# A change to a kernel

A Trainium2 kernel in raw Bass. Each change is traced through the code before it is run; then its result is given, and at the end why.

## The inputs

From the reference program:

~~~python
kernel_name = 'mk_seq_postln_d1_jaxref_r8_047b36'
_drawn_inputs = setup_inputs
def setup_inputs(seed: int=0):
    np.random.seed(seed)
    _w = jnp.asarray
    def _L0_attn_setup():
        import jax, jax.numpy as jnp
        import numpy as np
        B, T, C = (4, 256, 128)
        NH = 16
        HS = C // NH
        key = jax.random.key(seed)
        k1, k2, k3, k4, k5 = jax.random.split(key, 5)
        s_in = 1.0 / np.sqrt(C)
        x = jax.random.normal(k1, (B, T, C), dtype=jnp.float32)
        w_attn = jax.random.normal(k2, (C, 3 * C), dtype=jnp.float32) * s_in
        b_attn = jnp.zeros((3 * C,), dtype=jnp.float32)
        w_proj = jax.random.normal(k3, (C, C), dtype=jnp.float32) * s_in
        b_proj = jnp.zeros((C,), dtype=jnp.float32)
        return {'x': x, 'w_attn': w_attn, 'b_attn': b_attn, 'w_proj': w_proj, 'b_proj': b_proj}
    _L0_attn_in = _L0_attn_setup()
    def _L0_ffn_setup():
        import jax, jax.numpy as jnp
        import numpy as np
        DIM = 128
        def _reference_tuple_inner(x, W_r, W_k, W_v, mu_r, mu_k):
            B, T, C = x.shape
            x_prev = jnp.concatenate([jnp.zeros((B, 1, C), x.dtype), x[:, :-1, :]], axis=1)
            xr = mu_r * x + (1.0 - mu_r) * x_prev
            xk = mu_k * x + (1.0 - mu_k) * x_prev
            r = jax.nn.sigmoid(jnp.einsum('btc,dc->btd', xr, W_r))
            k = jnp.einsum('btc,dc->btd', xk, W_k)
            k_act = jnp.square(jax.nn.relu(k))
            out = r * jnp.einsum('btc,dc->btd', k_act, W_v)
            new_state = x[:, -1, :]
            return (out, new_state)
        key = jax.random.key(seed)
        ks = jax.random.split(key, 6)
        B, T, C = (8, 256, DIM)
        x = jax.random.normal(ks[0], (B, T, C), dtype=jnp.float32)
        s = 1.0 / np.sqrt(C)
        W_r = jax.random.uniform(ks[1], (C, C), jnp.float32, -s, s)
        W_k = jax.random.uniform(ks[2], (C, C), jnp.float32, -s, s)
        W_v = jax.random.uniform(ks[3], (C, C), jnp.float32, -s, s)
        mu_r = jax.random.uniform(ks[4], (C,), jnp.float32)
        mu_k = jax.random.uniform(ks[5], (C,), jnp.float32)
        return {'x': x, 'W_r': W_r, 'W_k': W_k, 'W_v': W_v, 'mu_r': mu_r, 'mu_k': mu_k}
    _L0_ffn_in = _L0_ffn_setup()
    _d = {'L0_attn_x': _L0_attn_in['x'], 'L0_attn_w_attn': _L0_attn_in['w_attn'], 'L0_attn_b_attn': _L0_attn_in['b_attn'], 'L0_attn_w_proj': _L0_attn_in['w_proj'], 'L0_attn_b_proj': _L0_attn_in['b_proj'], 'L0_ffn_W_r': _L0_ffn_in['W_r'], 'L0_ffn_W_k': _L0_ffn_in['W_k'], 'L0_ffn_W_v': _L0_ffn_in['W_v'], 'L0_ffn_mu_r': _L0_ffn_in['mu_r'], 'L0_ffn_mu_k': _L0_ffn_in['mu_k']}
    _x0 = _d['L0_attn_x']
    _d['L0_attn_x'] = jax.random.normal(jax.random.fold_in(jax.random.key(seed), 1), (8, 512, 128), dtype=_x0.dtype)
    del _x0
    return _d
def setup_inputs(seed=0):
    import zlib
    import numpy as np
    out = dict(_drawn_inputs(seed))
    spreads = {'L0_attn_b_attn': (0.0, 0.1), 'L0_attn_b_proj': (0.0, 0.1)}
    factors = {'L0_ffn_W_r': 3.02, 'L0_ffn_mu_r': 6.064}
    for name, (base, spread) in spreads.items():
        noise = np.random.default_rng([zlib.crc32(name.encode()), seed]).standard_normal(out[name].shape)
        drawn = base * np.exp(spread * noise) if base else spread * noise
        out[name] = jnp.asarray(drawn.astype(out[name].dtype))
    for name, factor in factors.items():
        out[name] = (out[name] * factor).astype(out[name].dtype)
    return out
~~~

## The kernel

This version passes the check below. Parts that the changes do not touch are left out, as marked.

~~~python
from contextlib import ExitStack
import concourse.bass as bass
from concourse import mybir
F32 = mybir.dt.float32
BF16 = mybir.dt.bfloat16
U32 = mybir.dt.uint32
ALU = mybir.AluOpType
ACT = mybir.ActivationFunctionType
P = 128
NB, T, C = 8, 512, 128
NH = 16
HD = C // NH
NT = T // P
# ... lines 14 to 17 left out
Q_PARTS = (0, 0, 0, 1, 1, 2)
K_PARTS = (0, 1, 2, 0, 1, 0)
BANDS = 8
MAX_BAND, MAX_STEP = len(Q_PARTS), 32
SIDES = 2
STACKED = NH // SIDES
HALFROWS = P // SIDES
GROUPS = 4
BATCHES = GROUPS // 2
BLK = 64
NBLK = T // BLK
VW = 32
EX_TILES = ((0,), (7, 1), (6, 2), (5, 3), (4,))
MX_TILES = ((7,), (6, 0), (5, 1), (4, 2), (3,))
UNITS = SIDES * len(EX_TILES)
STEPS = GROUPS * UNITS
# ... lines 34 to 57 stand in the diff
TABLES = {"PE": (PE_AT, PE_END), "ACT": (ACT_AT, ACT_END), "DVE": (DVE_AT, DVE_END), "POOL": (POOL_AT, POOL_END)}
GROUP_AT = {"parts": 1, "turn": 2}
SHARED = tuple(PE_AT)
AHEAD_OF_ALL = ("xT", "xT2", "q", "k", "v", "wT", "bp")
def due(engine, name, n):
    at, end = TABLES[engine]
    last = NB - 2 if at[name] > STEPS else NB - 1
    if name in end and n == last * STEPS + end[name]:
        return last
    s, rest = divmod(n - at[name], STEPS)
    first, last = (0, last - 1) if name in end else (1, last)
    return s if rest == 0 and first <= s <= last else None
# ... lines 70 to 77 left out
SHARED_USES = shared_uses()
def wait(eng, sem, value):
    if value > 0:
        eng.wait_ge(sem, value)
def block_kernel(nc, x, w_attn, b_attn, w_proj, b_proj, W_r, W_k, W_v, mu_r, mu_k, out):
    with ExitStack() as ctx:
        def sb(name, shape, dt=F32):
            return ctx.enter_context(nc.sbuf_tensor(name, shape, dt))
        def sem(name):
            return ctx.enter_context(nc.semaphore(name))
# ... lines 88 to 91 left out
        behind_b = sb("behind_b", [P, 2, BLK], BF16)
        idle = sb("idle", [P, T], BF16)
# ... lines 94 to 105 stand in the diff
        b_v_wide = sb("b_v_wide", [P, P])
        b_o = sb("b_o", [P, C])
        b_out = sb("b_out", [P, C])
        mu = [sb(f"mu{i}", [P, 1]) for i in range(2)]
# ... lines 110 to 113 left out
        x_res = [sb(f"x_res{i}", [P, NT, C]) for i in range(2)]
        xT = sb("xT", [P, T])
        q_part = sb("q_part", [P, 3, T], BF16)
        k_part = sb("k_part", [P, 3, T], BF16)
        q_full = sb("q_full", [P, T])
        k_full = sb("k_full", [P, T])
        q_rest = sb("q_rest", [P, T])
        k_rest = sb("k_rest", [P, T])
        q_st = [sb(f"q_st{i}", [P, STACKED, T], BF16) for i in range(2)]
# ... lines 123 to 135 stand in the diff
        mv = [sb(f"mv{i}", [P, NT, 2]) for i in range(2)]
        halves = [sb(f"halves{i}", [P, NT, 2]) for i in range(2)]
# ... lines 138 to 155 left out
        ex_ps = [bank_of(f"ex_ps{i}") for i in range(EX_BANKS)]
        pv_ps = bank_of("pv_ps")
# ... lines 158 to 170 stand in the diff
        m_hi, m_parts, m_turned = sem("m_hi"), sem("m_parts"), sem("m_turned")
        pv_done, y_turned, rden_done = sem("pv_done"), sem("y_turned"), sem("rden_done")
        yn_done, yn_turned = sem("yn_done"), sem("yn_turned")
        sh_full, sh_read = sem("sh_full"), sem("sh_read")
        head_full = {name: sem(f"{name}_full") for name in AHEAD_OF_ALL}
        head_read = {name: sem(f"{name}_read") for name in AHEAD_OF_ALL}
        high = [sem("q_high"), sem("k_high")]
        mid = [sem("q_mid"), sem("k_mid")]
        low = [sem("q_low"), sem("k_low")]
        rested = [sem("q_rested"), sem("k_rested")]
        xres_ready = sem("xres_ready")
# ... lines 182 to 186 left out
        apart_ready = [sem("apart_ready1"), sem("apart_ready2")]
        apart_sq_ready = [sem("apart_sq_ready1"), sem("apart_sq_ready2")]
# ... lines 189 to 196 stand in the diff
        kact_half, r_half, gate_half = sem("kact_half"), sem("r_half"), sem("gate_half")
        kv_half, gated_half, h2_half = sem("kv_half"), sem("gated_half"), sem("h2_half")
        x_d = x.rearrange("b (t p) c -> b p t c", p=P)
# ... lines 200 to 205 stand in the diff
            return 4 * (g % 2) + 2 * (g // 2) + ab
        def side_rows(s):
            return slice(s * HALFROWS, (s + 1) * HALFROWS)
        def half_rows(ab):
            return slice(ab * BLK, (ab + 1) * BLK)
# ... lines 211 to 222 left out
        def wait_full(eng, name, b):
            if b == 0 and name in AHEAD_OF_ALL:
                wait(eng, head_full[name], 1)
                return head_ps[name], head_read[name]
            wait(eng, sh_full, SHARED_USES[b, name])
            return sh_ps, sh_read
        def wait_read(eng, name, b):
            if b == 0 and name in AHEAD_OF_ALL:
                wait(eng, head_read[name], 1)
                if name == "xT":
                    wait(eng, head_read["xT2"], 1)
            else:
                wait(eng, sh_read, SHARED_USES[b, name])
        LAST = NB - 1
# ... lines 237 to 244 left out
        def in_bank(t):
            return slice(t * P % HALF, t * P % HALF + P)
        def load_bias(eng, i, bias):
            natural = b_attn[i * C:(i + 1) * C].rearrange("(s j d a) -> s d j a", s=SIDES, d=HD, a=1)
# ... lines 249 to 259 stand in the diff
            for band, band_part in enumerate((Q_PARTS, K_PARTS)[which]):
                if band_part == part:
                    eng.dma_start(st[band::BANDS, :, :], part_of[:, part, :]).then_inc(sem_of, 16)
        block = ctx.enter_context(nc.Block())
        @block.sync
        def _(sp):
            def stack_maxima(b, g):
                wait(sp, m_turned, b * GROUPS + g + 1)
                turned = m_turn[g % 2]
                for ab in range(2):
                    rows = q_st[b % 2][MAX_BAND::MAX_STEP, slot_of(g, ab), :].rearrange("r (i e q) -> r i e q", e=2, q=32)
                    for e in range(2):
                        first = (2 * ab + e) * 32
                        sp.dma_start(rows[:, :, e, :], turned[first:first + 32, :]
                                     ).then_inc(rows_stacked[g % 2], 16)
            def load_residual(b):
                wait(sp, x1_done, (b - 1) * NT)
                sp.dma_start(x_res[b % 2][:, :, :], x_d[b]).then_inc(xres_loaded[b % 2], 16)
            def store(b):
# ... lines 279 to 305 stand in the diff
                    for part in range(2):
                        for which in range(2):
                            stack(sp, which, part, b + 1)
# ... lines 309 to 315 left out
                if b + 2 < NB:
                    wait_read(sp, "xT", b)
# ... lines 318 to 322 left out
            for half in range(2):
                tiles = half_tiles(half)
                sp.wait_ge(o_done, LAST * NT + tiles.stop)
                sp.dma_start(out_d[LAST][:, tiles.start:tiles.stop, :], o_sb[:, tiles.start:tiles.stop, :]
                             ).then_inc(stored, 16)
            sp.wait_ge(stored, 16 * (NB + 1))
        @block.tensor
        def _(pe):
            mm = pe.matmul
# ... lines 332 to 337 stand in the diff
                ps, full = bank(name, b)
                for t in range(NT):
                    last = pe.transpose(ps[:, t * P:(t + 1) * P], src(t), ident[:, :])
                last.then_inc(full, 1)
            def x_transposed(b):
                wait(pe, xin_loaded[b % 2], (b // 2 + 1) * 16)
                transpose4("xT", b, lambda t: x_in[b % 2][:, t, :])
# ... lines 345 to 355 stand in the diff
                ps, full = bank("v", b)
                for j in range(NBLK):
                    for ab in range(2):
                        last = mm(ps[half_rows(ab), j * BLK:(j + 1) * BLK], xT[:, j * BLK:(j + 1) * BLK],
                                  w_v[:, :, ab, :], start=True, stop=True)
                last.then_inc(full, 1)
            def maxima(m):
# ... lines 363 to 371 stand in the diff
                    n = (i + 1) * BLK
                    for ab in range(2):
                        slot = slot_of(g, ab)
                        last = mm(ps[half_rows(ab), at:at + n], q_st[par][side_rows(s), slot, i * BLK:(i + 1) * BLK],
                                  k_st[par][side_rows(s), slot, 0:n], start=True, stop=True)
                    at += n
                last.then_inc(mx_full, 1)
# ... lines 379 to 457 left out
            for half, name in enumerate(("xT", "xT2")):
                for t in half_tiles(half):
                    last = pe.transpose(head_ps[name][:, in_bank(t)], x_in[0][:, t, :], ident[:, :])
                last.then_inc(head_full[name], 1)
            idle_products(IDLE[1], mx_ps[0])
            pe.wait_ge(consts_v, 3)
# ... lines 464 to 468 left out
            for m in range(WT_AT):
                maxima(m)
            pe.wait_ge(w_loaded, 64)
            ps, full = bank("wT", 0)
# ... lines 473 to 489 stand in the diff
                    logits(n)
                    while issued < min(MAXIMA, n + LEAD + 1 + AHEAD.get(n % STEPS, 0)):
                        maxima(issued)
                        issued += 1
                for at, parts in PV_AT.items():
                    B, rest = divmod(n - at, UNITS * 2)
# ... lines 496 to 543 left out
        def _(act):
            def copy(name, b, dst, cols=T):
                ps, read = wait_full(act, name, b)
                act.activation(dst, ps[:, 0:cols], ACT.Copy).then_inc(read, 1)
# ... lines 548 to 556 left out
                               ).then_inc(exp_done, 1)
# ... lines 558 to 572 stand in the diff
                for ab in range(2):
                    dst = vals[b % 2][half_rows(ab), :, :, ab * HD:(ab + 1) * HD].rearrange("p n j d -> p j n d")
                    src = ps[half_rows(ab), :].rearrange("p (j n d) -> p j n d", j=NBLK, d=HD)
                    last = act.activation(dst, src, ACT.Copy)
                last.then_inc(read, 1)
            def x1_columns(b):
                if b > 0:
# ... lines 580 to 585 stand in the diff
                for t in tiles:
                    act.activation(x1[:, t, :], h1[:, t, :], ACT.Identity, scale=rstd[0][:, t:t + 1],
                                   bias=shift[0][:, t:t + 1]).then_inc(x1_done, 1)
            def rectify(b):
                ps, read = wait_full(act, "kT", b)
# ... lines 591 to 615 stand in the diff
                if (b := due("ACT", "xT", n)) is not None:
                    copy("xT", b, xT[:, :])
# ... lines 618 to 627 stand in the diff
                    attention_normed(b, (2, 3))
                if (b := due("ACT", "x1T", n)) is not None:
                    x1_columns(b)
                if (b := due("ACT", "kT", n)) is not None:
# ... lines 632 to 637 stand in the diff
                               ).then_inc(x1T_copied, 1)
# ... lines 639 to 647 left out
        def _(dve):
            def reduce_maxima(m):
# ... lines 650 to 662 left out
                last.then_inc(mx_read, 1)
            def maxima_turned(G):
                wait(dve, m_parts, G + 1)
                wait(dve, rows_stacked[G % 2], G // 2 * ROW_DMAS)
# ... lines 667 to 673 stand in the diff
                                         op0=ALU.add, op1=ALU.subtract).then_inc(read, 1)
            def first_mids(i):
                name, part, rest = (("q", q_part, q_rest), ("k", k_part, k_rest))[i]
                wait_read(dve, name, 0)
                dve.tensor_copy(part[:, 1, :], rest[:, :]).then_inc(mid[i], 1)
            def first_lows(i):
                part, rest = ((q_part, q_rest), (k_part, k_rest))[i]
                dve.wait_ge(mid[i], 1)
                dve.tensor_tensor(part[:, 2, :], rest[:, :], part[:, 1, :], ALU.subtract).then_inc(low[i], 1)
# ... lines 683 to 686 left out
            def shares(B):
                wait(dve, y_turned, B + 1)
                wait(dve, yn_done, B - 1)
                dve.reciprocal(rden[B % 2][:, :, :], y_rows[B % 2][:, :, 2 * HD:2 * HD + 2]).then_inc(rden_done, 1)
            def attention_turned(b):
                wait(dve, yn_done, (b + 1) * BATCHES)
                if b > 0:
                    wait_full(dve, "proj", b - 1)
                dve.transpose(ynT[:, :], yn_rows[:, :, :, :].rearrange("p k h e -> p (k h e)")).then_inc(yn_turned, 1)
            def statistics(i, b, src, tiles):
# ... lines 697 to 731 stand in the diff
            for i in range(2):
                first_lows(i)
            for half in range(2):
                last = dve.tensor_copy(ident_b[half_rows(half), :], ident[half_rows(half), half * BLK:(half + 1) * BLK])
# ... lines 736 to 750 stand in the diff
                if rest == 0 and 1 <= G <= NB * GROUPS:
# ... lines 752 to 758 left out
                if (b := due("DVE", "Y1", n)) is not None:
                    sums_turned(b * BATCHES + 1)
                if (b := due("DVE", "Y1b", n)) is not None:
# ... lines 762 to 775 stand in the diff
                    ffn_statistics(b, (2, 3))
# ... lines 777 to 779 left out
            wait_full(dve, "proj", LAST - 1)
            for half in range(2):
                here = slice(half * T // 64, (half + 1) * T // 64)
                dve.transpose(y[:, here, :].rearrange("p k e -> p (k e)"), pv_ps[:, half_cols(half)]).then_inc(y_half, 1)
                dve.wait_ge(y_half, half + 1)
                dve.reciprocal(rden_last[:, here, :], y[:, here, 2 * HD:2 * HD + 2]).then_inc(rden_half, 1)
# ... lines 786 to 807 left out
            for half in range(2):
                tiles = half_tiles(half)
                dve.wait_ge(proj_half, half + 1)
                dve.tensor_tensor(h1[:, tiles.start:tiles.stop, :],
                                  proj_ps[half][:, 0:HALF].rearrange("p (t c) -> p t c", c=C),
                                  x_res[LAST % 2][:, tiles.start:tiles.stop, :], ALU.add).then_inc(h1_half, 1)
# ... lines 814 to 816 left out
            for half in range(2):
                cols = half_cols(half)
                dve.wait_ge(relu_half, half + 1)
                dve.tensor_tensor(kact[:, cols], relu[:, cols], relu[:, cols], ALU.mult).then_inc(kact_half, 1)
            for half in range(2):
                tiles = half_tiles(half)
# ... lines 823 to 833 stand in the diff
                half_normed(1, half, h2, o_sb, o_done)
        @block.gpsimd
        def _(pool):
            def parts(G):
                wait(pool, mx_read, (G + 1) * UNITS)
# ... lines 839 to 844 left out
            def rests(i, b):
                full, part, rest = ((q_full, q_part, q_rest), (k_full, k_part, k_rest))[i]
# ... lines 847 to 852 stand in the diff
                pool.tensor_tensor(part[:, 2, :], rest[:, :], part[:, 1, :], ALU.subtract).then_inc(low[i], 1)
# ... lines 854 to 861 stand in the diff
                wait(pool, yn_turned, B // BATCHES)
                pool.tensor_tensor(yn_rows[:, :, B % BATCHES, :].rearrange("p k (a d) -> p k a d", d=HD),
                                   y[:, :, 0:2 * HD].rearrange("p k (a d) -> p k a d", d=HD),
                                   rden[B % 2][:, :, :].unsqueeze(3).to_broadcast([P, T // 32, 2, HD]), ALU.mult
                                   ).then_inc(yn_done, 1)
            def deviations(i, b):
                even, odd = stats[i][:, :, 1:3], stats[i][:, :, 4:6]
                wait(pool, bn[i], b * NT + NT)
                wait(pool, (x1_done, o_done)[i], b * NT)
                pool.tensor_tensor(apart[i][:, :], even[:, :, 0], odd[:, :, 0], ALU.subtract).then_inc(apart_ready[i], 1)
                pool.tensor_tensor(halves[i][:, :, :], even, odd, ALU.add).then_inc(halves_ready[i], 1)
# ... lines 873 to 888 left out
                pool.tensor_tensor(shift[i][:, :], scaled[i][:, :, 0], rstd[i][:, :], ALU.mult
                                   ).then_inc(shift_ready[i], 1)
            def squares(b):
                wait_read(pool, "kT", b)
# ... lines 893 to 902 stand in the diff
                for t in range(NT):
                    pool.tensor_scalar(o_sb[:, t, :], h2[:, t, :], rstd[1][:, t:t + 1], shift[1][:, t:t + 1],
                                       ALU.mult, ALU.add).then_inc(o_done, 1)
            def ones_columns(par, before):
                for ab in range(2):
                    pool.memset(vals[par][half_rows(ab), :, :, 2 * HD + ab:2 * HD + ab + 1], 1.0).then_inc(consts_g, 1)
                    pool.wait_ge(consts_g, before + 1 + ab)
            pool.memset(ident[:, :], 0.0).then_inc(consts_g, 1)
            pool.wait_ge(consts_g, 1)
            pool.affine_select(out=ident[:, :], in_=ident[:, :], compare_op=ALU.not_equal, fill=1.0, base=0,
                               pattern=[[-1, P]], channel_multiplier=1).then_inc(consts_g, 1)
# ... lines 914 to 918 left out
            for ab in range(2):
                here = mask_wide[half_rows(ab), T - BLK:T]
# ... lines 921 to 925 left out
            for ab in range(2):
                here = behind[half_rows(ab), :, :]
# ... lines 928 to 946 stand in the diff
            pool.wait_ge(weights_mixed, 2)
            wait_read(pool, "wT", 0)
            for k, (w, share) in enumerate(((1, mu[1]), (1, mu_rest[1]), (0, mu[0]), (0, mu_rest[0]))):
# ... lines 950 to 957 stand in the diff
                    parts(G - 1)
                if (b := due("POOL", "deviations2", n)) is not None:
                    deviations(1, b)
                if (b := due("POOL", "norm2", n)) is not None:
                    ffn_normed(b)
                if (b := due("POOL", "residual", n)) is not None:
                    residual_biased(b)
                for i, name in enumerate(("q", "k")):
# ... lines 966 to 977 stand in the diff
                    squares(b)
                if (b := due("POOL", "add2", n)) is not None:
                    ffn_added(b)
            for i in range(2):
                for half in range(2):
                    tiles = half_tiles(half)
                    here = slice(tiles.start, tiles.stop)
# ... lines 985 to 987 left out
                    pool.wait_ge(var_ready[i], LAST + half + 1)
# ... lines 989 to 1008 left out
~~~

## The check

Each version is built for the chip and then run in the instruction-level simulator with its race detector on. The run must end, and the outputs must be finite and agree with the reference within bounds. A version can fail by a data race, a semaphore race, a deadlock, NaN or inf, wrong values, a read of memory that it has not written, or a refusal by the build. The simulator fills memory that was never written with NaN and refuses most reads of bytes that still belong to an earlier tile. The race detector takes semaphore waits and drains, with what follows from them, as order. Queue order serves between TensorE's matmuls and transposes, except in the row-tile case below; on another engine it does not order a compute instruction's write after an earlier compute instruction's read, whatever the distance. It also counts as data races, when nothing orders them, two engines on one PSUM bank and 32-partition quadrant, reads included; two matmuls from different row tiles of one tiling mode into one bank and quadrant; and two Pool instructions in which different Q7 cores both read or both write the same 16 partitions, the cores being counted from each operand's start partition. A wait on an engine's compute instruction covers its earlier compute instructions. Most reads of SBUF or PSUM bytes last written under another tensor's name are refused, padding included.

## Change 1, to the kernel above

~~~diff
--- before.py
+++ after.py
@@ -34,24 +34,22 @@
 PV_ORDER = ((0, 0), (1, 1), (1, 7), (2, 2), (2, 6), (3, 3), (3, 5), (4, 4))
 LEAD = 20
 MX_BANKS, EX_BANKS = 3, 3
-IDLE = (5, 2, 16)
-WT_AT = 8
+IDLE = (7, 2, 16)
+WT_AT = 14
 AHEAD = {2: 1, 8: 2, 9: 2, 13: 1, 18: -1, 19: -2, 20: -2, 21: -2, 22: -1, 23: -1, 24: -2, 25: -2, 26: -2, 27: -2,
          36: 1, 37: 2, 38: 2, 39: -1}
 PV_AT = {0: (0,), 5: (1,), 7: (2, 3, 4), 8: (5,), 11: (6, 7)}
 PE_AT = {"xT": -40, "q": -37, "k": -35, "v": -25, "proj": 57, "x1T": 68, "kT": 74, "r": 76, "kv": 78}
-ACT_AT = {"xT": -40, "q": -37, "k": -35, "q_mid": -32, "k_mid": -31, "v": -25, "norm1": 67, "norm1b": 67, "x1T": 68,
-          "kT": 73, "r": 76}
-DVE_AT = {"Y0": 37, "Y0b": 39, "Y1": 51, "Y1b": 52, "ynT": 54, "add1": 57, "stats1": 60, "stats1b": 58, "gated": 80,
-          "stats2": 87, "stats2b": 85}
-POOL_AT = {"q_rest": -35, "k_rest": -33, "q_low": -29, "k_low": -28, "yn0": 33, "yn1": 54, "residual": 6,
-           "deviations1": 64, "squares": 71, "add2": 81, "deviations2": 95, "norm2": 98}
+ACT_AT = {"xT": -40, "q": -37, "k": -35, "v": -25, "proj": 57, "norm1": 67, "norm1b": 67, "x1T": 68,
+          "kT": 73, "r": 76, "kv": 79}
+DVE_AT = {"Y0": 37, "Y0b": 39, "Y1": 51, "Y1b": 52, "ynT": 54, "stats1": 62, "stats1b": 62, "stats2": 87, "stats2b": 85}
+POOL_AT = {"q_rest": -35, "k_rest": -33, "q_mid": -32, "k_mid": -31, "q_low": -29, "k_low": -28, "yn0": 33, "yn1": 54, "add1": 57, "residual": 6,
+           "deviations1": 65, "squares": 71, "gated": 80, "add2": 83, "deviations2": 95, "norm2": 98}
 BEHIND = 80
 PE_END = {"proj": 59, "x1T": 70, "kT": 72, "r": 75, "kv": 77}
-ACT_END = {"norm1": 69, "norm1b": 69, "x1T": 69, "kT": 72, "r": 75}
-DVE_END = {"Y0": 35, "Y0b": 40, "Y1": 51, "Y1b": 52, "ynT": 54, "add1": 59, "stats1": 60, "stats1b": 74, "gated": 81,
-           "stats2": 86, "stats2b": 82}
-POOL_END = {"yn0": 31, "yn1": 55, "residual": 6, "deviations1": 62, "squares": 76, "add2": 87, "deviations2": 88,
+ACT_END = {"proj": 59, "norm1": 69, "norm1b": 69, "x1T": 69, "kT": 72, "r": 75, "kv": 78}
+DVE_END = {"Y0": 35, "Y0b": 40, "Y1": 51, "Y1b": 52, "ynT": 54, "stats1": 62, "stats1b": 74, "stats2": 86, "stats2b": 82}
+POOL_END = {"yn0": 31, "yn1": 55, "add1": 59, "residual": 6, "deviations1": 76, "squares": 76, "gated": 81, "add2": 87, "deviations2": 88,
             "norm2": 93}
 PV_END = {1: (0,), 3: (1, 2), 6: (3,), 8: (4,), 9: (5, 6, 7)}
 PV_LAST = {22: (0,), 23: (1, 2), 24: (3, 4, 5), 27: (6, 7)}
@@ -94,12 +92,16 @@
         neg_one = sb("neg_one", [2 * NH, T], BF16)
         zero_b = sb("zero_b", [2 * NH, T], BF16)
         w_in = sb("w_in", [P, 3 * C])
+        w_q0 = sb("w_q0", [P, C])
+        w_k0 = sb("w_k0", [P, C])
         w_q = sb("w_q", [P, C])
         w_k = sb("w_k", [P, C])
         w_o = sb("w_o", [P, C])
         w_ffn = sb("w_ffn", [P, 3, C])
         w_ffnT = sb("w_ffnT", [P, 3, C])
         w_mix = sb("w_mix", [P, 5, C])
+        b_q0 = sb("b_q0", [P, 1])
+        b_k0 = sb("b_k0", [P, 1])
         b_q = sb("b_q", [P, 1])
         b_k = sb("b_k", [P, 1])
         b_v = sb("b_v", [P, 1])
@@ -123,13 +125,14 @@
         k_st = [sb(f"k_st{i}", [P, STACKED, T], BF16) for i in range(2)]
         vals = [sb(f"vals{i}", [P, STACKED, NBLK, VW]) for i in range(2)]
         ynT = sb("ynT", [P, T])
+        proj_sb = sb("proj_sb", [P, T])
         h1 = sb("h1", [P, NT, C])
         x1 = sb("x1", [P, NT, C])
         x1T = sb("x1T", [P, 1 + T])
         gate = sb("gate", [P, NT, C])
         relu = sb("relu", [P, T])
         kact = sb("kact", [P, T])
-        gated = sb("gated", [P, NT, C])
+        kv_sb = sb("kv_sb", [P, NT, C])
         h2 = sb("h2", [P, NT, C])
         o_sb = sb("o_sb", [P, NT, C])
         stats = [sb(f"stats{i}", [P, NT, 6]) for i in range(2)]
@@ -158,13 +161,15 @@
         sh_ps = bank_of("sh_ps")
         head_ps = dict(zip(AHEAD_OF_ALL, (sh_ps, mx_ps[1], ex_ps[0], ex_ps[1], pv_ps, ex_ps[2], sh_ps)))
         w_in_loaded, w_loaded = sem("w_in_loaded"), sem("w_loaded")
-        b_qk_loaded, vecs_loaded = sem("b_qk_loaded"), sem("vecs_loaded")
+        b_first_loaded, b_qk_loaded = sem("b_first_loaded"), sem("b_qk_loaded")
+        b_v_loaded, vecs_loaded = sem("b_v_loaded"), sem("vecs_loaded")
         xin_loaded = [sem(f"xin_loaded{i}") for i in range(2)]
         xres_loaded = [sem(f"xres_loaded{i}") for i in range(2)]
         consts_g, consts_v, idle_ready = sem("consts_g"), sem("consts_v"), sem("idle_ready")
         mask_ready, weights_mixed = sem("mask_ready"), sem("weights_mixed")
         ones_stacked = [sem(f"ones_stacked{i}") for i in range(2)]
         q_stacked, k_stacked = sem("q_stacked"), sem("k_stacked")
+        first_stacked = [sem(f"first_stacked{g}") for g in range(GROUPS)]
         rows_stacked = [sem(f"rows_stacked{i}") for i in range(2)]
         mx_full, mx_read = sem("mx_full"), sem("mx_read")
         ex_full, exp_done = sem("ex_full"), sem("exp_done")
@@ -189,8 +194,9 @@
         apart_eps_ready = [sem("apart_eps_ready1"), sem("apart_eps_ready2")]
         rstd_ready = [sem("rstd_ready1"), sem("rstd_ready2")]
         shift_ready = [sem("shift_ready1"), sem("shift_ready2")]
-        x1_done, o_done, h2_done = sem("x1_done"), sem("o_done"), sem("h2_done")
+        h1_done, x1_done, o_done, h2_done = sem("h1_done"), sem("x1_done"), sem("o_done"), sem("h2_done")
         kact_done, stored = sem("kact_done"), sem("stored")
+        gate_used, kv_used = sem("gate_used"), sem("kv_used")
         y_half, rden_half, yn_half, ynT_half = sem("y_half"), sem("rden_half"), sem("yn_half"), sem("ynT_half")
         proj_half, h1_half, x1T_half = sem("proj_half"), sem("h1_half"), sem("x1T_half")
         x1T_copied, kT_half, relu_half = sem("x1T_copied"), sem("kT_half"), sem("relu_half")
@@ -200,6 +206,7 @@
         out_d = out.rearrange("b (t p) c -> b p t c", p=P)
         Q_DMAS = 16 * (len(Q_PARTS) + 1)
         K_DMAS = 16 * len(K_PARTS)
+        FIRST_DMAS = Q_DMAS - 16 + K_DMAS
         ROW_DMAS = 16 * 4
         EXPS, MAXIMA = NB * STEPS, NB * STEPS
         def slot_of(g, ab):
@@ -249,11 +256,27 @@
             for s in range(SIDES):
                 eng.dma_start(bias[side_rows(s), :], natural[s],
                               allow_slow_non_contiguous=True).then_inc(b_qk_loaded, 16)
+        def load_first_bias(eng, i, bias):
+            natural = b_attn[i * C:(i + 1) * C].rearrange("(s g j d a) -> g s d j a", s=SIDES, g=GROUPS, d=HD, a=1)
+            for g in range(GROUPS):
+                for s in range(SIDES):
+                    first = (g * SIDES + s) * STACKED * 2
+                    eng.dma_start(bias[first:first + STACKED * 2, :], natural[g, s],
+                                  allow_slow_non_contiguous=True).then_inc(b_first_loaded, 16)
+        def stack_first(eng, which, g, parts=range(3)):
+            pair = slot_of(g, 0) // 2
+            rows, slots = slice(32 * pair, 32 * pair + 32), slice(2 * pair, 2 * pair + 2)
+            st, part_of = ((q_st[0], q_part), (k_st[0], k_part))[which]
+            for part in parts:
+                wait(eng, (high, mid, low)[part][which], 1)
+                for band, band_part in enumerate((Q_PARTS, K_PARTS)[which]):
+                    if band_part == part:
+                        eng.dma_start(st[band::BANDS, slots, :], part_of[rows, part, :]).then_inc(first_stacked[g], 16)
         def stack(eng, which, part, b):
             par = b % 2
             if part == 0:
                 wait(eng, exp_done, (b - 1) * STEPS)
-                if which == 0 and b > 0:
+                if which == 0:
                     eng.dma_start(q_st[par][MAX_BAND::MAX_STEP, :, :], zero_b[:, :]).then_inc(q_stacked, 16)
             st, part_of, sem_of = ((q_st[par], q_part, q_stacked), (k_st[par], k_part, k_stacked))[which]
             wait(eng, (high, mid, low)[part][which], b + 1)
@@ -279,27 +302,22 @@
                 wait(sp, o_done, b * NT + NT)
                 sp.dma_start(out_d[b], o_sb[:, :, :]).then_inc(stored, 16)
             sp.dma_start(x_in[0][:, :, :], x_d[0]).then_inc(xin_loaded[0], 16)
-            load_bias(sp, 0, b_q)
+            load_first_bias(sp, 0, b_q0)
             sp.wait_ge(consts_v, 1)
             sp.wait_ge(consts_g, 4)
-            sp.dma_start(q_st[0][MAX_BAND::MAX_STEP, :, :], zero_b[:, :]).then_inc(q_stacked, 16)
+            sp.dma_start(q_st[0][MAX_BAND::MAX_STEP, :, :], zero_b[:, :]).then_inc(first_stacked[0], 16)
             sp.wait_ge(consts_g, 5)
             sp.dma_start(k_st[0][MAX_BAND::MAX_STEP, :, :], neg_one[:, :]).then_inc(ones_stacked[0], 16)
-            for part in range(3):
-                stack(sp, 0, part, 0)
-            for w, wd in enumerate((W_r, W_k, W_v)):
-                sp.dma_start(w_ffn[:, w, :], wd).then_inc(w_loaded, 16)
-            sp.dma_start(w_o[:, :], w_proj).then_inc(w_loaded, 16)
-            sp.dma_start(b_v[:, :], b_attn[2 * C:3 * C].rearrange("(p a) -> p a", a=1)).then_inc(vecs_loaded, 16)
-            sp.dma_start(b_o[:, :], b_proj.partition_broadcast(P)).then_inc(vecs_loaded, 16)
-            for i, m in enumerate((mu_r, mu_k)):
-                sp.dma_start(mu[i][:, :], m.rearrange("(p a) -> p a", a=1)).then_inc(vecs_loaded, 16)
+            for g in (0, 1, 2):
+                stack_first(sp, 0, g)
             sp.dma_start(x_in[1][:, :, :], x_d[1]).then_inc(xin_loaded[1], 16)
-            sp.wait_ge(consts_g, 9)
+            sp.wait_ge(consts_g, 10)
             sp.dma_start(k_st[1][MAX_BAND::MAX_STEP, :, :], neg_one[:, :]).then_inc(ones_stacked[1], 16)
-            sp.wait_ge(consts_v, 6)
             stack_maxima(0, 0)
+            stack_first(sp, 0, 3)
             load_residual(0)
+            for i, bias in enumerate((b_q, b_k)):
+                load_bias(sp, i, bias)
             for b in range(NB):
                 stack_maxima(b, 1)
                 if b + 1 < NB:
@@ -332,6 +350,8 @@
             def bank(name, b):
                 if b == 0 and name in AHEAD_OF_ALL:
                     return head_ps[name], head_full[name]
+                if SHARED_USES[b, name] == 1:
+                    wait_read(pe, "bp", 0)
                 wait(pe, sh_read, SHARED_USES[b, name] - 1)
                 return sh_ps, sh_full
             def transpose4(name, b, src):
@@ -345,11 +365,11 @@
             def queries(b):
                 wait_read(pe, "xT", b)
                 ps, full = bank("q", b)
-                mm(ps[:, :], w_q[:, :], xT[:, :], start=True, stop=True).then_inc(full, 1)
+                mm(ps[:, :], (w_q if b else w_q0)[:, :], xT[:, :], start=True, stop=True).then_inc(full, 1)
             def keys(b):
                 wait_read(pe, "xT", b)
                 ps, full = bank("k", b)
-                mm(ps[:, :], w_k[:, :], xT[:, :], start=True, stop=True).then_inc(full, 1)
+                mm(ps[:, :], (w_k if b else w_k0)[:, :], xT[:, :], start=True, stop=True).then_inc(full, 1)
             def values(b):
                 wait_read(pe, "xT", b)
                 w_v = w_in[:, 2 * C:3 * C].rearrange("p (n e d) -> p n e d", e=2, d=HD)
@@ -363,9 +383,11 @@
                 G, u = divmod(m, UNITS)
                 b, g = divmod(G, GROUPS)
                 par, (s, tiles) = b % 2, mx_unit(u)
-                if g == 0 and u == 0:
-                    wait(pe, q_stacked, b * Q_DMAS + Q_DMAS)
-                    wait(pe, k_stacked, b * K_DMAS + K_DMAS)
+                if b == 0 and u == 0:
+                    wait(pe, first_stacked[g], FIRST_DMAS + (16 if g == 0 else 0))
+                elif g == 0 and u == 0:
+                    wait(pe, q_stacked, b * Q_DMAS)
+                    wait(pe, k_stacked, b * K_DMAS)
                 wait(pe, mx_read, m - MX_BANKS + 1)
                 ps, at = mx_ps[m % MX_BANKS], 0
                 for i in tiles:
@@ -473,17 +495,16 @@
             for w in range(3):
                 last = pe.transpose(ps[:, w * P:(w + 1) * P], w_ffn[:, w, :], ident[:, :])
             last.then_inc(full, 1)
-            pe.wait_ge(consts_v, 7)
+            for m in range(WT_AT, LEAD):
+                maxima(m)
+            pe.wait_ge(consts_v, 8)
             wait_read(pe, "xT", 0)
             ps, full = bank("bp", 0)
             mm(ps[:, 0:C], b_v_wide[:, :], w_o[:, :], start=True, stop=True).then_inc(full, 1)
-            for m in range(WT_AT, LEAD):
-                maxima(m)
             issued = LEAD
             pe.wait_ge(ones_stacked[1], 16)
-            pe.wait_ge(consts_g, 14)
-            pe.wait_ge(consts_v, 5)
-            for name in AHEAD_OF_ALL[2:]:
+            pe.wait_ge(consts_g, 15)
+            for name in AHEAD_OF_ALL[2:-1]:
                 wait_read(pe, name, 0)
             for n in range(EXPS + BEHIND):
                 if n < EXPS:
@@ -558,15 +579,16 @@
             q_and_k = (("q", q_part, q_rest, b_q, q_full), ("k", k_part, k_rest, b_k, k_full))
             def highs(i, b):
                 name, part, _, bias, full = q_and_k[i]
-                wait(act, (q_stacked, k_stacked)[i], b * (Q_DMAS, K_DMAS)[i])
+                if b == 0:
+                    bias = (b_q0, b_k0)[i]
+                if b == 1:
+                    for g in range(GROUPS):
+                        wait(act, first_stacked[g], FIRST_DMAS + (16 if g == 0 else 0))
+                wait(act, (q_stacked, k_stacked)[i], (b - 1) * (Q_DMAS, K_DMAS)[i])
                 ps, read = wait_full(act, name, b)
                 act.activation(part[:, 0, :], ps[:, :], ACT.Identity, bias=bias[:, 0:1]).then_inc(high[i], 1)
                 if b > 0:
                     act.activation(full[:, :], ps[:, :], ACT.Identity, bias=bias[:, 0:1]).then_inc(read, 1)
-            def mids(i, b):
-                name, part, rest, _, _ = q_and_k[i]
-                wait(act, rested[i], b)
-                act.activation(part[:, 1, :], rest[:, :], ACT.Copy).then_inc(mid[i], 1)
             def values(b):
                 wait(act, pv_done, (b - 1) * BATCHES)
                 ps, read = wait_full(act, "v", b)
@@ -580,6 +602,9 @@
                     wait_full(act, "kT", b - 1)
                     wait_full(act, "r", b - 1)
                 copy("x1T", b, x1T[:, 1:1 + T])
+            def attention_copied(b):
+                wait(act, h1_done, b)
+                copy("proj", b, proj_sb[:, :])
             def attention_normed(b, tiles):
                 wait(act, h2_done, b)
                 wait(act, shift_ready[0], b + 1)
@@ -591,25 +616,37 @@
                 wait(act, kact_done, b)
                 act.activation(relu[:, :], ps[:, :], ACT.Relu).then_inc(read, 1)
             def gates(b):
-                if b > 0:
-                    wait_read(act, "kv", b - 1)
+                wait(act, gate_used, b)
                 ps, read = wait_full(act, "r", b)
                 act.activation(gate[:, :, :], ps[:, :].rearrange("p (t c) -> p t c", t=NT), ACT.Tanh, scale=0.5
                                ).then_inc(read, 1)
+            def ffn_copied(b):
+                wait(act, kv_used, b)
+                copy("kv", b, kv_sb[:, :, :].rearrange("p t c -> p (t c)"))
             act.dma_start(w_in[:, :], w_attn).then_inc(w_in_loaded, 16)
-            load_bias(act, 1, b_k)
+            load_first_bias(act, 1, b_k0)
             ps, read = wait_full(act, "xT", 0)
             act.activation(xT[:, 0:HALF], ps[:, 0:HALF], ACT.Copy).then_inc(read, 1)
-            act.wait_ge(b_qk_loaded, 64)
+            act.wait_ge(b_first_loaded, 16 * 4 * GROUPS)
             highs(0, 0)
             highs(1, 0)
             act.wait_ge(consts_g, 5)
-            for part in range(3):
-                stack(act, 1, part, 0)
+            for g in (0, 1):
+                stack_first(act, 1, g)
+            for w, wd in enumerate((W_r, W_k, W_v)):
+                act.dma_start(w_ffn[:, w, :], wd).then_inc(w_loaded, 16)
+            act.dma_start(w_o[:, :], w_proj).then_inc(w_loaded, 16)
+            act.dma_start(b_v[:, :], b_attn[2 * C:3 * C].rearrange("(p a) -> p a", a=1)).then_inc(b_v_loaded, 16)
+            stack_first(act, 1, 2)
             act.wait_ge(consts_g, 8)
             values(0)
             copy("wT", 0, w_ffnT[:, :, :].rearrange("p w c -> p (w c)"), 3 * C)
-            act.wait_ge(consts_g, 12)
+            act.dma_start(b_o[:, :], b_proj.partition_broadcast(P)).then_inc(vecs_loaded, 16)
+            for i, m in enumerate((mu_r, mu_k)):
+                act.dma_start(mu[i][:, :], m.rearrange("(p a) -> p a", a=1)).then_inc(vecs_loaded, 16)
+            stack_first(act, 1, 3)
+            act.wait_ge(consts_g, 13)
+            act.wait_ge(b_qk_loaded, 64)
             for n in range(EXPS + BEHIND):
                 if n < EXPS:
                     exps(n)
@@ -618,10 +655,10 @@
                 for i, name in enumerate(("q", "k")):
                     if (b := due("ACT", name, n)) is not None:
                         highs(i, b)
-                    if (b := due("ACT", f"{name}_mid", n)) is not None:
-                        mids(i, b)
                 if (b := due("ACT", "v", n)) is not None:
                     values(b)
+                if (b := due("ACT", "proj", n)) is not None:
+                    attention_copied(b)
                 if (b := due("ACT", "norm1", n)) is not None:
                     attention_normed(b, (0, 1))
                 if (b := due("ACT", "norm1b", n)) is not None:
@@ -632,6 +669,8 @@
                     rectify(b)
                 if (b := due("ACT", "r", n)) is not None:
                     gates(b)
+                if (b := due("ACT", "kv", n)) is not None:
+                    ffn_copied(b)
             for half in range(2):
                 act.wait_ge(x1T_half, half + 1)
                 act.activation(x1T[:, 1 + half * HALF:1 + (half + 1) * HALF], x1T_ps[half][:, 0:HALF], ACT.Copy
@@ -667,7 +706,7 @@
                 dve.transpose(m_turn[G % 2][:, :], m_part[:, :, :, :].rearrange("p s a i -> p (s a i)")
                               ).then_inc(m_turned, 1)
             def first_rests(i):
-                name, part, rest, bias = (("q", q_part, q_rest, b_q), ("k", k_part, k_rest, b_k))[i]
+                name, part, rest, bias = (("q", q_part, q_rest, b_q0), ("k", k_part, k_rest, b_k0))[i]
                 wait(dve, high[i], 1)
                 ps, read = wait_full(dve, name, 0)
                 dve.scalar_tensor_tensor(out=rest[:, :], in0=ps[:, :], scalar=bias[:, 0:1], in1=part[:, 0, :],
@@ -697,35 +736,25 @@
                 wait(dve, rstd_ready[i], b)
                 for t in tiles:
                     dve.bn_stats(stats[i][:, t, :], src[:, t, :]).then_inc(bn[i], 1)
-            def attention_added(b):
-                wait(dve, xres_ready, b + 1)
-                wait(dve, x1_done, b * NT)
-                ps, read = wait_full(dve, "proj", b)
-                dve.tensor_tensor(h1[:, :, :], ps[:, :].rearrange("p (t c) -> p t c", t=NT), x_res[b % 2][:, :, :],
-                                  ALU.add).then_inc(read, 1)
             def attention_statistics(b, tiles):
-                wait_read(dve, "proj", b)
+                wait(dve, h1_done, b + 1)
                 statistics(0, b, h1, tiles)
-            def ffn_gated(b):
-                wait(dve, h2_done, b)
-                ps, read = wait_full(dve, "kv", b)
-                wait_read(dve, "r", b)
-                dve.scalar_tensor_tensor(out=gated[:, :, :], in0=gate[:, :, :], scalar=1.0,
-                                         in1=ps[:, :].rearrange("p (t c) -> p t c", t=NT),
-                                         op0=ALU.add, op1=ALU.mult).then_inc(read, 1)
             def ffn_statistics(b, tiles):
                 wait(dve, h2_done, b + 1)
                 statistics(1, b, h2, tiles)
             dve.memset(idle[:, :].bitcast(U32), 0).then_inc(idle_ready, 1)
             dve.memset(q_st[0][:, :, :].bitcast(U32), 0).then_inc(consts_v, 1)
             dve.wait_ge(w_in_loaded, 16)
-            for i, w in enumerate((w_q, w_k)):
-                dve.tensor_copy(w[:, :].rearrange("p (s d j) -> p s d j", s=SIDES, d=HD),
-                                w_in[:, i * C:(i + 1) * C].rearrange("p (s j d) -> p s d j", s=SIDES, d=HD)
-                                ).then_inc(consts_v, 1)
+            for i, w in enumerate((w_q0, w_k0)):
+                for s in range(SIDES):
+                    last = dve.tensor_copy(
+                        w[:, :].rearrange("p (g s d j) -> p s g d j", g=GROUPS, s=SIDES, d=HD)[:, s],
+                        w_in[:, i * C + s * HALFROWS:i * C + (s + 1) * HALFROWS]
+                        .rearrange("p (g j d) -> p g d j", g=GROUPS, d=HD))
+                last.then_inc(consts_v, 1)
             ps, read = wait_full(dve, "xT2", 0)
             dve.tensor_copy(xT[:, HALF:T], ps[:, 0:HALF]).then_inc(read, 1)
-            dve.wait_ge(b_qk_loaded, 64)
+            dve.wait_ge(b_first_loaded, 16 * 4 * GROUPS)
             for i in range(2):
                 first_rests(i)
                 first_mids(i)
@@ -736,15 +765,19 @@
             last.then_inc(consts_v, 1)
             dve.wait_ge(mask_ready, 6)
             dve.tensor_copy(behind_b[:, :, :], behind[:, :, :]).then_inc(consts_v, 1)
-            dve.memset(q_st[1][:, :, :].bitcast(U32), 0).then_inc(consts_v, 1)
+            for i, w in enumerate((w_q, w_k)):
+                dve.tensor_copy(w[:, :].rearrange("p (s d j) -> p s d j", s=SIDES, d=HD),
+                                w_in[:, i * C:(i + 1) * C].rearrange("p (s j d) -> p s d j", s=SIDES, d=HD)
+                                ).then_inc(consts_v, 1)
             for n in range(-LEAD, EXPS + BEHIND):
                 m = n + LEAD
                 if m < MAXIMA:
                     reduce_maxima(m)
-                if m == WT_AT - 2:
-                    dve.wait_ge(vecs_loaded, 64)
+                if m == WT_AT:
+                    dve.wait_ge(b_v_loaded, 16)
                     dve.tensor_copy(b_v_wide[:, :], b_v[:, 0:1].to_broadcast([P, P])).then_inc(consts_v, 1)
-                if m == UNITS + 2:
+                if m == LEAD:
+                    dve.wait_ge(vecs_loaded, 48)
                     ps, read = wait_full(dve, "bp", 0)
                     dve.tensor_tensor(b_out[:, :], ps[:, 0:C], b_o[:, :], ALU.add).then_inc(read, 1)
                 G, rest = divmod(m + 1 - GROUP_AT["turn"], UNITS)
@@ -762,14 +795,10 @@
                     shares(b * BATCHES + 1)
                 if (b := due("DVE", "ynT", n)) is not None:
                     attention_turned(b)
-                if (b := due("DVE", "add1", n)) is not None:
-                    attention_added(b)
                 if (b := due("DVE", "stats1", n)) is not None:
                     attention_statistics(b, (0, 1))
                 if (b := due("DVE", "stats1b", n)) is not None:
                     attention_statistics(b, (2, 3))
-                if (b := due("DVE", "gated", n)) is not None:
-                    ffn_gated(b)
                 if (b := due("DVE", "stats2", n)) is not None:
                     ffn_statistics(b, (0, 1))
                 if (b := due("DVE", "stats2b", n)) is not None:
@@ -823,11 +852,12 @@
                 here = slice(tiles.start, tiles.stop)
                 dve.wait_ge(kv_half, half + 1)
                 dve.wait_ge(gate_half, half + 1)
-                dve.scalar_tensor_tensor(out=gated[:, here, :], in0=gate[:, here, :], scalar=1.0,
+                dve.wait_ge(kv_used, LAST)
+                dve.scalar_tensor_tensor(out=kv_sb[:, here, :], in0=gate[:, here, :], scalar=1.0,
                                          in1=kv_ps[half][:, 0:HALF].rearrange("p (t c) -> p t c", c=C),
                                          op0=ALU.add, op1=ALU.mult).then_inc(gated_half, 1)
                 dve.wait_ge(gated_half, half + 1)
-                dve.tensor_tensor(h2[:, here, :], gated[:, here, :], x1[:, here, :], ALU.add).then_inc(h2_half, 1)
+                dve.tensor_tensor(h2[:, here, :], kv_sb[:, here, :], x1[:, here, :], ALU.add).then_inc(h2_half, 1)
                 sum_statistics(1, half, h2, h2_half)
             dve.wait_ge(stored, 16 * LAST)
             for half in range(2):
@@ -847,6 +877,10 @@
                 wait(pool, high[i], b + 1)
                 wait_read(pool, ("q", "k")[i], b)
                 pool.tensor_tensor(rest[:, :], full[:, :], part[:, 0, :], ALU.subtract).then_inc(rested[i], 1)
+            def mids(i, b):
+                part, rest = ((q_part, q_rest), (k_part, k_rest))[i]
+                wait(pool, rested[i], b)
+                pool.tensor_copy(part[:, 1, :], rest[:, :]).then_inc(mid[i], 1)
             def lows(i, b):
                 part, rest = ((q_part, q_rest), (k_part, k_rest))[i]
                 wait(pool, mid[i], b + 1)
@@ -854,8 +888,16 @@
             def residual_biased(b):
                 par = b % 2
                 wait(pool, xres_loaded[par], (b // 2 + 1) * 16)
+                if b == 0:
+                    wait_read(pool, "bp", 0)
                 pool.tensor_tensor(x_res[par][:, :, :], x_res[par][:, :, :],
                                    b_out[:, :].unsqueeze(1).to_broadcast([P, NT, C]), ALU.add).then_inc(xres_ready, 1)
+            def attention_added(b):
+                wait_read(pool, "proj", b)
+                wait(pool, xres_ready, b + 1)
+                wait(pool, x1_done, b * NT)
+                pool.tensor_tensor(h1[:, :, :], proj_sb[:, :].rearrange("p (t c) -> p t c", t=NT), x_res[b % 2][:, :, :],
+                                   ALU.add).then_inc(h1_done, 1)
             def normalise(B):
                 y = y_rows[B % 2]
                 wait(pool, rden_done, B + 1)
@@ -893,10 +935,16 @@
                 if b > 0:
                     wait_full(pool, "kv", b - 1)
                 pool.tensor_tensor(kact[:, :], relu[:, :], relu[:, :], ALU.mult).then_inc(kact_done, 1)
+            def ffn_gated(b):
+                wait_read(pool, "kv", b)
+                wait_read(pool, "r", b)
+                wait(pool, o_done, b * NT)
+                pool.tensor_tensor(h2[:, :, :], gate[:, :, :], kv_sb[:, :, :], ALU.mult).then_inc(gate_used, 1)
+                wait(pool, gate_used, b + 1)
+                pool.tensor_tensor(h2[:, :, :], h2[:, :, :], kv_sb[:, :, :], ALU.add).then_inc(kv_used, 1)
             def ffn_added(b):
-                wait_read(pool, "kv", b)
-                wait(pool, o_done, b * NT)
-                pool.tensor_tensor(h2[:, :, :], gated[:, :, :], x1[:, :, :], ALU.add).then_inc(h2_done, 1)
+                wait(pool, kv_used, b + 1)
+                pool.tensor_tensor(h2[:, :, :], h2[:, :, :], x1[:, :, :], ALU.add).then_inc(h2_done, 1)
             def ffn_normed(b):
                 wait(pool, stored, b * 16)
                 wait(pool, shift_ready[1], b + 1)
@@ -928,19 +976,21 @@
                 pool.affine_select(out=here, in_=here, compare_op=ALU.is_ge, fill=MASKED, base=0,
                                    pattern=[[0, 2], [1, BLK]], channel_multiplier=-1).then_inc(mask_ready, 1)
                 pool.wait_ge(mask_ready, 5 + ab)
+            pool.wait_ge(low[1], 1)
             pool.memset(vals[0][:, :, :, :], 0.0).then_inc(consts_g, 1)
             pool.wait_ge(consts_g, 6)
             ones_columns(0, 6)
             pool.memset(k_st[1][:, :, :].bitcast(U32), 0).then_inc(consts_g, 1)
+            pool.memset(q_st[1][:, :, :].bitcast(U32), 0).then_inc(consts_g, 1)
             pool.memset(vals[1][:, :, :, :], 0.0).then_inc(consts_g, 1)
-            pool.wait_ge(consts_g, 10)
-            ones_columns(1, 10)
+            pool.wait_ge(consts_g, 11)
+            ones_columns(1, 11)
             pool.memset(exponent[:, :], -0.5).then_inc(consts_g, 1)
             pool.memset(x1T[:, 0:1], 0.0).then_inc(consts_g, 1)
             for k, factor in enumerate((-0.5, 1.0 / C)):
                 pool.memset(factors[:, :, k], factor).then_inc(consts_g, 1)
             parts(0)
-            pool.wait_ge(vecs_loaded, 64)
+            pool.wait_ge(vecs_loaded, 48)
             for i in range(2):
                 pool.tensor_scalar(mu_rest[i][:, :], mu[i][:, :], -1.0, 1.0, ALU.mult, ALU.add
                                    ).then_inc(weights_mixed, 1)
@@ -950,8 +1000,7 @@
                 pool.tensor_scalar(w_mix[:, k, :], w_ffnT[:, w, :], share[:, 0:1], None, ALU.mult
                                    ).then_inc(weights_mixed, 1)
             pool.tensor_scalar(w_mix[:, 4, :], w_ffnT[:, 2, :], 0.5, None, ALU.mult).then_inc(weights_mixed, 1)
-            pool.wait_ge(consts_g, 16)
-            wait_read(pool, "bp", 0)
+            pool.wait_ge(consts_g, 17)
             for n in range(-LEAD, EXPS + BEHIND):
                 G, rest = divmod(n + LEAD + 1 - GROUP_AT["parts"], UNITS)
                 if rest == 0 and 2 <= G <= NB * GROUPS:
@@ -966,12 +1015,17 @@
                     if (b := due("POOL", f"{name}_rest", n)) is not None:
                         rests(i, b)
                 for i, name in enumerate(("q", "k")):
+                    if (b := due("POOL", f"{name}_mid", n)) is not None:
+                        mids(i, b)
+                for i, name in enumerate(("q", "k")):
                     if (b := due("POOL", f"{name}_low", n)) is not None:
                         lows(i, b)
                 if (b := due("POOL", "yn0", n)) is not None:
                     normalise(b * BATCHES)
                 if (b := due("POOL", "yn1", n)) is not None:
                     normalise(b * BATCHES + 1)
+                if (b := due("POOL", "add1", n)) is not None:
+                    attention_added(b)
                 if (b := due("POOL", "deviations1", n)) is not None:
                     deviations(0, b)
                 if (b := due("POOL", "squares", n)) is not None:
~~~

### Trace

1. The diff, in order.
   - Schedule constants: `IDLE`, `WT_AT` 8→14. `q_mid`, `k_mid`, `add1`, `gated` move to `POOL_AT`; `proj`, `kv` join `ACT_AT`.
   - Buffers: `w_q0`, `w_k0`, `b_q0`, `b_k0`, `proj_sb`, `kv_sb`; `gated` goes.
   - Semaphores: `b_first_loaded`, `b_v_loaded`, `first_stacked[g]`, `h1_done`, `gate_used`, `kv_used`.
   - Helpers `load_first_bias`, `stack_first`; `stack` now serves b >= 1.
   - SP prologue: batch 0 stacked per group; weights and vectors move to the ACT queue; the wait on `consts_g` becomes 10.
   - PE: first shared use waits for `bp`; batch 0 uses `w_q0`/`w_k0`; new waits in `maxima`; `bp` after all LEAD maxima.
   - ACT: `mids` removed; `attention_copied`, `ffn_copied` added and dispatched.
   - DVE: `attention_added`, `ffn_gated` and their dispatches removed; the tail uses `kv_sb`.
   - Pool: `mids`, `attention_added`, `ffn_gated` added; `ffn_added` changed; `q_st[1]` memset; the loop gains dispatches.

2. Head layout for batch 0. `w_q0` columns are (g s d j), copied from `s*64 + (g j d)`; the bias rows start at `(g*SIDES+s)*16` in (d j). `slot_of(g,0)` is 0, 4, 2, 6, so `pair` is 0, 2, 1, 3. Rows `32*pair` hold (s d j), and `st[band::BANDS, slots, :]` is 16 × 2 × T with slots `2*pair`, `2*pair+1`. The same head lands in the same slot as in `stack`. Each copy operand has the partition plus three free dims, in SBUF on VectorE. Closed.

3. Do the `first_stacked` counts agree? `FIRST_DMAS = 16*7 - 16 + 16*6` = 192; per group there are six q and six k DMAs, 12*16 = 192, and group 0 adds the zero row. PE waits for 208 on group 0 and 192 on the others, the final totals, so no partial value is waited on. The Trainium skill, on why a DMA increments by 16, says only the full count shows that the data landed; the totals keep to that. For b >= 1, `q_stacked` gains 112 each and PE waits `b*Q_DMAS`; `highs(b)` waits `(b-1)*Q_DMAS`, and for b = 1 all four `first_stacked`. Closed.

4. Bias counts. `b_first_loaded`: two biases × 8 DMAs × 16 = 256 = `16*4*GROUPS`. `b_qk_loaded`: 4 × 16 = 64, issued by SP before its loop and awaited by ACT before its own. `b_v_loaded` is 16, `vecs_loaded` 3 × 16 = 48. All agree.

5. `consts_g`: after 5 come `vals[0]` 6, ones 7 and 8, `k_st[1]` 9, `q_st[1]` 10, `vals[1]` 11, ones 12 and 13, exponent 14, `x1T` 15, factors 16 and 17. The waits 10, 11, 13, 15, 17 match. `consts_v`: 1, then 2 and 3 (`w_q0`, `w_k0`), 4 `ident_b`, 5 `behind_b`, 6 and 7 `w_q`/`w_k`, 8 `b_v_wide`. PE's wait for 8 covers the first use of `w_q` at b = 1.

6. Can the prologue hang? Pool's `pool.wait_ge(low[1], 1)` is met by DVE's `first_lows(1)`, which precedes DVE's `mask_ready` wait; Pool's masks precede that Pool wait. No cycle there. PE maxima 0..13 need groups 0 and 1, which ACT stacks before loading `w_ffn`. DVE at m = 11 needs `parts(0)`, which waits for `mx_read` 10. At m = 14 it needs `b_v_loaded`, issued by ACT before `values(0)`. `vecs_loaded` follows ACT's `wT` copy, and PE's `wT` needs maxima only to 13. SP's `stack_maxima(0, 0)` needs `m_turned` 1, set at m = 11, so the `load_bias` DMAs are reached. At n = 0 PE issues `maxima(20)`, DVE reduces it and then reads `bp`; the printed PE loop issues maxima before the PV work, and the place of the shared-bank work is left out. No cycle appears in the printed lines.

7. `mids` on Pool. `rests(i, 1)` is due at n = 5 and 7, `mids` at 8 and 9, `lows` at 11 and 12. `wait(pool, rested[i], b)` orders the read of `rest` after the write. The earlier DMA reads of `part` are ordered through `highs(1)`, `high[i]` and `rests`. GpSimd operands are SBUF, so its lack of PSUM access is respected. Closed.

8. `proj`. ACT's `attention_copied` is called at n = 57 for b = 0 and increments `sh_read`. Pool's `add1` is due at 57 and is dispatched by the added pair `if (b := due("POOL", "add1", n)) is not None:` / `attention_added(b)`. It writes `h1` and raises `h1_done`, for which DVE's statistics wait at 62 and ACT's next copy waits with `wait(act, h1_done, b)`. Every new wait has an incrementer that is called.

9. The gate path, semaphores first. `kv_used` and `gate_used` are each incremented in one place, Pool's new `ffn_gated`: `.then_inc(gate_used, 1)` on the product and `.then_inc(kv_used, 1)` on the sum. Their waiters are `gates(b)` with `gate_used >= b`, `ffn_copied(b)` with `kv_used >= b`, `ffn_added(b)` with `kv_used >= b + 1`, and DVE's tail with `kv_used >= LAST` = 7. For b = 0 the two ACT waits are zero and are skipped.

10. Who calls `ffn_gated`? The DVE dispatch of `"gated"` is deleted. `POOL_AT` holds `"gated": 80` and `POOL_END` holds 81, but `due` only returns a batch number when asked. The Pool loop in order: parts, `deviations2`, `norm2`, `residual`, rests, mids, lows, `yn0`, `yn1`, `add1`, `deviations1`, `squares`, `add2`.

11. Could the call sit in a left-out line? The last Pool hunk spans old lines 966 to 977 and grows from 12 to 17 lines: three for the mids loop, two for `add1`. Old line 978 is `squares(b)`, 979 and 980 are `if (b := due("POOL", "add2", n)) is not None:` and `ffn_added(b)`, and 981 is the tail's `for i in range(2):`. The loop from old 958 to 980 is entirely printed, apart from what its hunk replaces. No `due("POOL", "gated", n)` is there. The left-out tail is unchanged, and Pool had no `ffn_gated` for it to call in the passing version.

12. Following it to n = 83: `due("POOL", "add2", 83)` has `at` = 83 > 40, so `last` is 6, `divmod(0, 40)` gives b = 0, and `ffn_added(0)` runs `wait(pool, kv_used, 1)`. `kv_used` stays 0, so Pool stops. `h2_done` stays 0: DVE's `ffn_statistics(0, ...)` waits for `h2_done >= 1` and ACT's `attention_normed(1, ...)` for `h2_done >= 1`. ACT's `gates(1)` would also lack `gate_used`. DVE's stop ends reductions, so PE starves, and SP's `store(0)` waits for `o_done` 4, which never comes.

13. Before that point: does unwritten `h2` get read? `ffn_added` would read it, but it sits behind the wait. The statistics sit behind `h2_done`. `kv_sb` is written by ACT for b = 0 and never read. So no bad read comes first, and steps 2 to 8 found no race in the prologue or the first batch.

14. Forecast: the certain fault on every schedule is the `kv_used` wait in `ffn_added(0)` whose sole incrementer is never issued. The layout, stacking counts and `proj` path close. The run should stop with Pool, then DVE, ACT, PE and SP, waiting for ever.

Verdict before the run: it deadlocks (chance of passing: 2 in 100).

### Result

The version deadlocked.

~~~text
DeadlockException: Deadlock detected!
simulate(): machine quiescent with 60 timeline(s) still parked — deadlock:
  core 0 I-1814: parked on SemWait { wait: SyncWait { sync_type: semaphore, id: 126, ant_name: Some("mx_read"), wait_mode: sem_ge_imm, wait_value: Some(107), wait_reg: None }, receive_overhead_ns: 29 }
  core 0 I-220: parked on SemWait { wait: SyncWait { sync_type: semaphore, id: 155, ant_name: Some("q_mid"), wait_mode: sem_ge_imm, wait_value: Some(4), wait_reg: None }, receive_overhead_ns: 0 }
  core 0 I-5349: parked on SemWait { wait: SyncWait { sync_type: semaphore, id: 127, ant_name: Some("ex_full"), wait_mode: sem_ge_imm, wait_value: S
~~~

## Trying a fix

Step 10 found it: `ffn_gated` is never dispatched. Pool stops at n = 83, as step 12 says, before `mids` of batch 3, hence `q_mid` 4. DVE stops at n = 85 with `mx_read` 106, hence `maxima(109)` parked on 107. The message is cut at `ex_full`.

~~~diff
--- before.py
+++ after.py
@@ -1031,4 +1031,6 @@
                 if (b := due("POOL", "squares", n)) is not None:
                     squares(b)
+                if (b := due("POOL", "gated", n)) is not None:
+                    ffn_gated(b)
                 if (b := due("POOL", "add2", n)) is not None:
                     ffn_added(b)
~~~

Pool now runs `ffn_gated` at 80, or 81 at the end, before `add2` at 83 or 87. That raises `gate_used` and `kv_used` once per batch, to 7 for DVE's tail. Its `kv` input comes from ACT's copy at 79. The risk is what the first stop hid: the final schedule, where `deviations1` moved to 76 behind `yn0` at 31, and left-out tail lines. The printed order appears acyclic. Chance of passing: 80 in 100.

The patched version passed the check.

The pass confirms the missing dispatch and, in the simulator, the final schedule that the forecast doubted; the patched version was not run on a chip. The patch cures the fault: the gate product is computed and its semaphores rise. It gives up nothing of the change, and the printed loops show no other missing dispatch. Both semaphores rise to 7, but of the two the printed VectorE tail waits only on `kv_used`.

## Why change 1 failed

The deciding rule comes from the code: a semaphore wait needs an increment that is issued, and a definition with an entry in `POOL_AT` issues nothing. Before the change, VectorE's loop dispatched its own `ffn_gated`, and `ffn_added` waited for that function's increment through `wait_read(pool, "kv", b)`. A chip would hang too, since the debugging page of the Trainium skill names unsatisfiable semaphore waits as a cause of hangs.

The trace in hindsight. The forecast before the run was right. Steps 9 to 12 decided it.

Step 6 is false where it says "groups 0 and 1, which ACT stacks": ACT stacks only the keys of those groups, and SP stacks the queries with `stack_first(sp, 0, g)`.

Step 6 also left open where the shared-bank work stands in left-out lines. The failing run got past the prologue into later batches, and the patched version settles that doubt for the simulator. The closings in steps 2 to 5, 7 and 8 agree with that pass, except that the last sentence of step 8 holds only for the `proj` path: as a statement about every new wait it is false, since the `kv_used` wait has no incrementer that is called.

Step 9 leaves one waiter out of its list: `ffn_gated` itself waits with `wait(pool, gate_used, b + 1)`. The verdict does not change, since that function is never called.

Step 12 is wrong about where SP stops. The parked wait for `q_mid` 4 is that of SP's `stack` for batch 3, so SP stopped there and not in `store(0)`. The ACT wait that it names, in `attention_normed(1, ...)` at n = 107, was not reached either, because PE stopped at `maxima(109)`, which it issues at n = 88.

To carry over. When work moves from one engine's schedule to another, check that each new function is called in the new engine's loop, as well as defined and listed in its table. For each wait on a new semaphore, find increments that are actually issued, that add up to its count, and that do not themselves depend on that wait.
